# A change to a kernel

A Trainium2 kernel in raw Bass for eight cores. Each change is traced through the code before it is run; then its result is given, and at the end why.

## The inputs

From the reference program:

~~~python
kernel_name = 'mk_decoder_preln_d2_seqx_r4_160f4c'
~~~

The reference program's inputs, by name, type and shape, before any split over the cores:

~~~text
x: float32 [8, 256, 256]
ctx_768: float32 [8, 256, 192]
mask_BxS2_bk0: bool [8, 256]
L0_attn_in_proj_w: float32 [1024, 256]
L0_attn_conv_w: float32 [512, 4]
L0_attn_conv_b: float32 [512]
L0_attn_x_proj_w: float32 [96, 512]
L0_attn_dt_proj_w: float32 [512, 64]
L0_attn_dt_proj_b: float32 [512]
L0_attn_A_log: float32 [512, 16]
L0_attn_D: float32 [512]
L0_attn_conv_w_b: float32 [512, 4]
L0_attn_conv_b_b: float32 [512]
L0_attn_x_proj_w_b: float32 [96, 512]
L0_attn_dt_proj_w_b: float32 [512, 64]
L0_attn_dt_proj_b_b: float32 [512]
L0_attn_A_b_log: float32 [512, 16]
L0_attn_D_b: float32 [512]
L0_attn_out_proj_w: float32 [256, 512]
L0_xattn_ln1_g: float32 [256]
L0_xattn_ln1_b: float32 [256]
L0_xattn_ln2_g: float32 [192]
L0_xattn_ln2_b: float32 [192]
L0_xattn_Wq: float32 [256, 256]
L0_xattn_bq: float32 [256]
L0_xattn_Wk: float32 [192, 256]
L0_xattn_bk: float32 [256]
L0_xattn_Wv: float32 [192, 256]
L0_xattn_bv: float32 [256]
L0_xattn_Wo: float32 [256, 256]
L0_xattn_bo: float32 [256]
L0_ffn_weight: float32 [256, 256]
L1_attn_W_DQ: float32 [256, 32]
L1_attn_b_DQ: float32 [32]
L1_attn_W_UQ: float32 [32, 1024]
L1_attn_b_UQ: float32 [1024]
L1_attn_W_DKV: float32 [256, 32]
L1_attn_b_DKV: float32 [32]
L1_attn_W_UK: float32 [32, 1024]
L1_attn_b_UK: float32 [1024]
L1_attn_W_UV: float32 [32, 1024]
L1_attn_b_UV: float32 [1024]
L1_attn_W_QR: float32 [32, 256]
L1_attn_b_QR: float32 [256]
L1_attn_W_KR: float32 [256, 32]
L1_attn_b_KR: float32 [32]
L1_attn_W_O: float32 [1024, 256]
L1_attn_b_O: float32 [256]
L1_xattn_ln_x_g: float32 [192]
L1_xattn_ln_x_b: float32 [192]
L1_xattn_ln_l_g: float32 [256]
L1_xattn_ln_l_b: float32 [256]
L1_xattn_qn_g: float32 [64]
L1_xattn_kn_g: float32 [64]
L1_xattn_Wq: float32 [256, 256]
L1_xattn_Wkv: float32 [512, 192]
L1_xattn_Wlkv: float32 [512, 256]
L1_xattn_Wo: float32 [256, 256]
L1_xattn_bo: float32 [256]
L1_ffn_U1: float32 [256, 64]
L1_ffn_V1: float32 [64, 1024]
L1_ffn_b1: float32 [1024]
L1_ffn_U2: float32 [1024, 64]
L1_ffn_V2: float32 [64, 256]
L1_ffn_b2: float32 [256]
~~~

## The kernel

This version passes the check below. Parts that the changes do not touch are left out, as marked.

~~~python
from contextlib import ExitStack
import concourse.bass as bass
from concourse import mybir
F32 = mybir.dt.float32
U8 = mybir.dt.uint8
BF16 = mybir.dt.bfloat16
ALU = mybir.AluOpType
ACT = mybir.ActivationFunctionType
AX_X = mybir.AxisListType.X
P = 128
NCORES = 8
SEQ, DM = 256, 256
T = SEQ // P
EPS = 1e-5
BANK = 512
DIN, NSTATE, TAPS, RANK = 512, 16, 4, 64
CH = DIN // P
W = CH * SEQ
PAD = TAPS - 1
ROW = PAD + SEQ + PAD
XD = RANK + 2 * NSTATE
ONES_ROW = XD
C_CONVW, C_CONVB, C_D, C_ALOG = 0, CH * TAPS, CH * TAPS + CH, CH * TAPS + 2 * CH
# ... lines 24 to 33 left out
NH, DK, LAT, ROPE = 8, 128, 32, 32
KEYW = LAT + ROPE + 1
QROW = 64
DH = 64
H1 = DM // DH
FF, LR = 1024, 64
MASKED = -1e30
PAIRS = NH // 2
QUADS = PAIRS + H1
COLS = {}
# ... lines 44 to 59 left out
GROUPS = {"head": HEAD, "inproj": INPROJ, "proj": PROJ, "context": CONTEXT, "layers": LAYERS}
# ... lines 61 to 78 left out
def carve(region, shapes):
    views, at = {}, 0
    for name, shape in shapes:
        n = columns(shape)
        view = region[0:shape[0], at:at + n]
        if len(shape) == 3:
            view = view.rearrange("p (a b) -> p a b", a=shape[1])
        elif len(shape) == 4:
            view = view.rearrange("p (a b c) -> p a b c", a=shape[1], b=shape[2])
        views[name] = view
        at += n
    return views
def chunks(ap):
# ... lines 92 to 98 stand in the diff
    decay_ready inject_ready injected scanned c_mm read_dve read_pool y_summed
    spare_mm spare_saved gate_ready gated gated_turned gated_act gated_dve k1c_mm k1c_saved v1c_saved k1c_turned k1c_t_saved outproj_mm
# ... lines 101 to 110 stand in the diff
        def sb(name, shape, dt=F32):
            return stack.enter_context(nc.sbuf_tensor(name, shape, dt))
        s = {n: stack.enter_context(nc.semaphore(n)) for n in SEMAPHORES}
        region = {g: sb(f"{g}_sb", [P, group_columns(g)]) for g in GROUPS}
        w = {}
        for g, shapes in GROUPS.items():
            w.update(carve(region[g], shapes))
        ident, cols, in_x, in_z, xp_w, dt_w, out_w = (w[n] for n in "ident cols in_x in_z xp_w dt_w out_w".split())
        lcols, ctx_sb, wk0, wv0, wq0, wq0t, wo0, wkv1 = (w[n] for n in "lcols ctx wk0 wv0 wq0 wq0t wo0 wkv1".split())
        wf, w_dq, w_kv, uq_t, uk_t, uv_t, w_o, fold_q = (w[n] for n in "wf w_dq w_kv uq_t uk_t uv_t w_o fold_q".split())
        wq1, wlkv1, wo1, u1, v1w, u2, v2w = (w[n] for n in "wq1 wlkv1 wo1 u1 v1w u2 v2w".split())
        rows = sb("rows", [P, NROWS])
        mask_u8 = sb("mask_u8", [1, SEQ], U8)
# ... lines 124 to 137 left out
        xdbl = sb("xdbl", [P, 2, SEQ])
        bt = sb("bt", [P, 2, T, 2 * NSTATE])
        b_region = sb("b_region", [P, NSTATE * SEQ])
# ... lines 141 to 154 left out
        gated = inject[:, 1, :].rearrange("p (t c k) -> p t c k", t=T, c=CH)
# ... lines 156 to 159 left out
        c_norm = sb("c_norm", [P, T, DC])
        c0_t = sb("c0_t", [P, 2, SEQ])
        c1_t = sb("c1_t", [P, 2, SEQ])
        context_kv = carve(sb("context_kv", [P, 4 * SEQ]), (("k0_t", (P, 2, SEQ)), ("v0_t", (P, 2, SEQ))))
# ... lines 164 to 170 stand in the diff
        g_sc = sb("g_sc", [P, 2])
        qb = sb("qb", [P, 2])
        kb_row = sb("kb_row", [1, SEQ])
        k1c = sb("k1c", [P, T, DM])
# ... lines 175 to 180 left out
        var = sb("var_sb", [P, T])
        rstd = sb("rstd_sb", [P, T])
        scales = sb("scales", [P, 4])
        after_soft = {**carve(soft_region, (("buv_rep", (P, NH, P)), ("k_sq", (P, T * DM)))),
# ... lines 185 to 197 stand in the diff
        ckvn = sb("ckvn", [P, T, LAT])
        v1 = sb("v1", [P, 4, DM])
        k_ss = sb("k_ss_sb", [P, 4 * T])
        ms = sb("ms_sb", [P, 2, 4 * T])
        rms = sb("rms_sb", [P, 2, 4 * T])
        q_rms = rms[:, 1, :].rearrange("p (t h) -> p t h", t=T)
        ps = stack.enter_context(nc.psum_tensor("ps", [P, 8 * BANK], F32))
        BK = [ps[:, BANK * i:BANK * (i + 1)] for i in range(8)]
        D = [ps[:, 2 * BANK * i:2 * BANK * (i + 1)] for i in range(4)]
        Y, INJECT = D[0], [D[1], D[2]]
        DT = [D[0], D[2]]
        CB, SPARE = BK[6], BK[7]
# ... lines 210 to 216 stand in the diff
        c_dram = nc.dram_tensor("c_scratch", [2, NPOOL, SEQ], F32, kind="Internal").ap()
        c_in = [[s[f"c_{way}_{g}"] for g in range(len(C_GROUPS))] for way in ("first", "second")]
        def col(name, c=0, n=P):
            at = COLS[name][0] + c
            return lcols[0:n, at:at + 1]
        def row(name, n=DM):
            return rows[:, ROWS[name]:ROWS[name] + n]
        def half(ap, h):
            return ap[:, h * BANK:(h + 1) * BANK]
# ... lines 226 to 235 left out
        def _(sp):
            sp.dma_start(x_sb[:, :, :], dram["x"].rearrange("p (t d) -> p t d", t=T)).then_inc(s["x_in"], 16)
            for g in ("head", "inproj", "proj", "context"):
                sp.dma_start(region[g][:, :], dram[g]).then_inc(s[f"{g}_in"], 16)
# ... lines 240 to 257 left out
        def _(pool):
# ... lines 259 to 324 left out
            pool.tensor_tensor(buv_rep[:, :, :], ones[:, :].unsqueeze(1).broadcast_to([P, NH, P]),
                               lcols[:, COLS["buv"][0]:COLS["buv"][0] + NH].unsqueeze(2).broadcast_to([P, NH, P]), ALU.mult).then_inc(s["buv_rep"], 1)
# ... lines 327 to 330 left out
            def add_bias(n, name):
                pool.wait_ge(s["normed"], T * n + T)
                pool.tensor_tensor(x_sb[:, :, :], x_sb[:, :, :], row(name).unsqueeze(1).broadcast_to([P, T, DM]), ALU.add).then_inc(s["x_biased"], 1)
            def rms_root(k):
                pool.wait_ge(s["ms"], k + 1)
                pool.tensor_tensor(rms[:, k, :], ms[:, k, :], half_c[:, 0:4 * T], ALU.pow).then_inc(s["rms"], 1)
# ... lines 337 to 342 left out
            inverse_root(2)
            pool.wait_ge(s["bias_folded"], 1)
            add_bias(2, "bo")
            inverse_root(3)
# ... lines 347 to 352 stand in the diff
        def _(act):
# ... lines 354 to 360 stand in the diff
                               scale=cols[:, d, C_CONVW + TAPS * c:C_CONVW + TAPS * c + 1]).then_inc(s["conv_first"], 1)
            def conv_silu(d, c):
                act.wait_ge(s["conv_sum"], d * CH + c + 1)
                act.activation(xc[d][:, c, :], xc[d][:, c, :], ACT.Silu).then_inc(s["xc_ready"], 1)
# ... lines 365 to 367 left out
            for c in range(CH):
# ... lines 369 to 376 left out
            act.activation(xdbl[0:XD, 0, :], BK[6][0:XD, 0:SEQ], ACT.Copy).then_inc(s["xdbl_saved"], 1)
# ... lines 378 to 380 left out
            def soft_exp(d, h):
                act.wait_ge(s["sp_abs"], 2 * d + h + 1)
                act.activation(half(soft[d]["exp"], h), half(soft[d]["abs"], h), ACT.Exp, scale=-1.0).then_inc(s["sp_exp"], 1)
# ... lines 384 to 406 left out
            def spare(name):
# ... lines 408 to 416 left out
                elif name in ("k0", "v0"):
                    dst, bias = {"k0": (k0_t, "bk"), "v0": (v0_t, "bv")}[name]
# ... lines 419 to 435 left out
            for step in range(STEPS):
                d, n = divmod(step, NSTATE)
                lo, hi = (1, SEQ) if d == 0 else (0, SEQ - 1)
# ... lines 439 to 448 left out
                for c in range(CH):
                    at = c * NSTATE + state_of(step)
                    if n == 0 and c % 2 == 0:
                        act.wait_ge(s["delta_ready"], 2 * d + c // 2 + 1)
                    last = act.activation(chunks(decay[step % DBUF])[:, c, lo:hi], chunks(delta[d])[:, c, lo:hi], ACT.Exp,
                                          scale=a_neg[:, d, at:at + 1])
                    if step == 0 and c % 2:
# ... lines 456 to 458 left out
                        copy(du_t[0][:, :, 2 * h * P:(2 * h + 2) * P], half(D[1], h).rearrange("p (t e) -> p t e", t=T)).then_inc(s["du_t_saved"], 1)
# ... lines 460 to 462 left out
            act.activation(tern[:, 0, :], wf.rearrange("p c n -> p (c n)"), ACT.Abs, accum_out=scales[:, 0:1]).then_inc(s["abs_done"], 1)
            spare("ternary")
            act.wait_ge(s["gated_turned"], 1)
            copy(gated[:, 0, :, :].rearrange("p c k -> p (c k)"), half(D[2], 0)).then_inc(s["gated_act"], 1)
            act.wait_ge(s["k1c_mm"], 1)
            copy(k1c[:, :, :].rearrange("p t d -> p (t d)"), SPARE)
            act.activation(c_sq[:, :], SPARE, ACT.Square).then_inc(s["k1c_saved"], 1)
            def turned(n, g=None, b=None):
                act.wait_ge(s["turned"], T * n + 1)
                if g is None:
                    act.activation(x_t[:, :, 0:P], BK[4][:, 0:2 * P].rearrange("p (c k) -> p c k", c=2), ACT.Copy).then_inc(s["turned_act"], 1)
                else:
                    act.activation(x_t[:, 0, 0:P], BK[4][:, 0:P], ACT.Identity, scale=col(g), bias=col(b))
                    act.activation(x_t[:, 1, 0:P], BK[4][:, P:2 * P], ACT.Identity, scale=col(g, 1), bias=col(b, 1)).then_inc(s["turned_act"], 1)
# ... lines 477 to 491 stand in the diff
            turned(0)
            for c in range(T):
                act.wait_ge(s["max0"], c + 1)
                act.activation(pe_[:, 0, c * SEQ:(c + 1) * SEQ], BK[c][:, 0:SEQ], ACT.Exp,
                               bias=negm[:, 0, c:c + 1], accum_out=rsum[:, c, 0:1]).then_inc(s["exp0"], 1)
            act.wait_ge(s["p0_turned"], 1)
            act.activation(p_t[:, 0, 0:SEQ], BK[6][:, 0:SEQ], ACT.Copy).then_inc(s["p0_act"], 1)
            act.wait_ge(s["k1c_mm"], 2)
            copy(v1[:, 0:2, :].rearrange("p t d -> p (t d)"), BK[4]).then_inc(s["v1c_saved"], 1)
            turned(1)
            act.wait_ge(s["k1c_turned"], 1)
            copy(k1_t[:, :, 0:SEQ], SPARE.rearrange("p (c k) -> p c k", c=2)).then_inc(s["k1c_t_saved"], 1)
            act.wait_ge(s["fold_mm"], 2)
            prod = BK[2][QROW:QROW + LAT + 1, 0:NH * (LAT + 1)].rearrange("p (h n) -> p h n", h=NH)
            act.activation(fold_v[:, :, :].rearrange("p c n -> p (c n)"), BK[6], ACT.Copy).then_inc(s["fold_saved"], 1)
            turned(2)
            act.activation(fold_q[QROW:QROW + LAT + 1, :, 0:LAT], prod[:, :, 0:LAT], ACT.Copy).then_inc(s["fold_saved"], 1)
            act.activation(fold_q[QROW:QROW + LAT + 1, :, KEYW - 1:KEYW], prod[:, :, LAT:LAT + 1], ACT.Copy).then_inc(s["fold_saved"], 1)
            act.wait_ge(s["cq_mm"], 1)
            act.activation(cq[QROW:QROW + LAT, :], BK[1][QROW:QROW + LAT, 0:SEQ], ACT.Identity,
                           bias=lcols[QROW:QROW + LAT, COLS["bdq"][0]:COLS["bdq"][0] + 1]).then_inc(s["cq_saved"], 1)
            def head_saved(q):
                act.wait_ge(s["head_mm"], q + 1)
                act.activation(qh[:, 2 * q:2 * q + 2, :], half(D[3], q % 2).rearrange("p (h n) -> p h n", h=2), ACT.Copy,
                               scale=sc_mla).then_inc(s["head_saved"], 1)
            def quad_turned(quad):
                act.wait_ge(s["p_turned"], quad + 1)
                if quad >= 2:
                    act.wait_ge(s["pv_mm"], quad - 1)
                act.activation(p_t[:, quad % 2, 0:BANK], turned_in(quad)[:, 0:BANK], ACT.Copy).then_inc(s["pt_act"], 1)
# ... lines 522 to 524 left out
            exps(0, D[0], 4, SEQ)
            head_saved(2)
            exps(1, D[1], 4, SEQ)
            head_saved(3)
            for q in range(PAIRS):
                quad_turned(q)
                if q + 2 < PAIRS:
                    exps(q + 2, D[q % 2], 4, SEQ)
            heads_out(PAIRS)
            turned(3, "lnl_g", "lnl_b")
# ... lines 535 to 555 stand in the diff
            for i, m in enumerate(H_CHUNKS):
                act.wait_ge(s["h_mm"], i + 1)
                act.activation(h_sb[:, m, :], H_BANKS[i][:, 0:SEQ], ACT.Gelu_apprx_tanh,
                               bias=col("b1", m)).then_inc(s["gelu"], 1)
            act.wait_ge(s["qt_mm"], 1)
            act.activation(qt5[:, :], BK[2][:, SEQ:2 * SEQ], ACT.Copy).then_inc(s["qt_saved"], 1)
        @block.tensor
        def _(pe):
            def rows_times(dst, src_t, weight, lo=0, n=DM, kp=(P, P)):
# ... lines 565 to 575 left out
            spin = ones[:, :].bitcast(BF16)
            def keep_warm(n, bank):
                for _ in range(n):
                    pe.matmul(bank[:, 0:SEQ], spin[:, 0:P], spin, start=True, stop=True, skip_group_check=True)
            def turn_rows(banks, src, width=DM):
                for c in range(2):
                    n = min(P, width - c * P)
                    for t in range(T):
                        at = c * SEQ if banks[0] is banks[1] else 0
                        last = pe.transpose(banks[c][0:n, at + t * P:at + (t + 1) * P], src[:, t, c * P:c * P + n], ident[:, :])
                return last
            pe.wait_ge(s["consts"], 2)
            keep_warm(22, BK[6])
            pe.wait_ge(s["head_in"], 16)
            for c in range(2):
                for t in range(T):
                    pe.wait_ge(s["m_normed"], t + 1)
                    last = pe.transpose(BK[6 + c][:, t * P:(t + 1) * P], m_norm[:, t, c * P:(c + 1) * P], ident[:, :])
# ... lines 594 to 600 stand in the diff
                last.then_inc(s["inproj_mm"], 1)
            for t in range(T):
                for c in range(2):
                    last = pe.matmul(half(Y, t), norm_t[:, c, t * P:(t + 1) * P], in_z[:, c, :], start=c == 0, stop=c == 1)
                last.then_inc(s["z_mm"], 1)
            def x_proj(d):
                if d:
                    pe.wait_ge(s["xdbl_saved"], d)
                for c in range(CH):
                    pe.wait_ge(s["xc_ready"], d * CH + c + 1)
# ... lines 611 to 614 left out
            def b_turned(d):
# ... lines 616 to 618 left out
                for t in range(T):
                    at = (d * T + t) * 2 * NSTATE
                    last = pe.transpose(SPARE[:, at:at + 2 * NSTATE], xdbl[RANK:RANK + 2 * NSTATE, d, t * P:(t + 1) * P],
                                        ident[RANK:RANK + 2 * NSTATE, RANK:RANK + 2 * NSTATE])
                last.then_inc(s["bt_mm"], 1)
# ... lines 624 to 630 stand in the diff
                    last = dt_proj(DT[0][:, c * SEQ:(c + 1) * SEQ], 0, c)
                last.then_inc(s["dt_mm"], 1)
            b_turned(0)
# ... lines 634 to 670 left out
            def c_row(step):
# ... lines 672 to 674 left out
                at = RANK + NSTATE + state_of(step)
# ... lines 676 to 769 left out
            for t in range(T):
                tile_turned(0, t)
                for c in range(2):
                    last = pe.matmul(BK[t][:, 0:SEQ], x_t[:, c, t * P:(t + 1) * P], gq_t[:, c, :], start=False, stop=c == 1,
                                     skip_group_check=True)
# ... lines 775 to 799 left out
            for h in range(NH):
                at = h % 4 * LAT
# ... lines 802 to 804 left out
            for h in range(NH):
                at = h * (LAT + 1)
# ... lines 807 to 829 left out
            pe.wait_ge(s["bias_folded"], 1)
            for t in range(T):
# ... lines 832 to 835 left out
                if t == T - 1:
                    last_q.then_inc(s["cq_mm"], 1)
                    last.then_inc(s["kk_mm"], 1)
            def head(q):
                if q >= 2:
                    pe.wait_ge(s["head_saved"], q - 1)
                for hh in range(2):
                    last = pe.matmul(half(D[3], q % 2)[:, hh * SEQ:(hh + 1) * SEQ], fold_q[QROW:QROW + LAT + 1, 2 * q + hh, :], cq[QROW:QROW + LAT + 1, :], start=True, stop=True)
                last.then_inc(s["head_mm"], 1)
            def score(q):
                if q >= 2:
                    pe.wait_ge(s["pexp"], 4 * (q - 1))
                pe.wait_ge(s["head_saved"], q + 1)
                for c in range(T):
                    for hh in range(2):
                        at = (c * 2 + hh) * SEQ
                        last = pe.matmul(D[q % 2][:, at:at + SEQ], qh[:, 2 * q + hh, c * P:(c + 1) * P], kk[:, :], start=True, stop=True)
                    last.then_inc(s["scored"], 1)
            def turn_p(quad, n, keys):
                if turned_in(quad) is not TB:
                    pe.wait_ge(s["pexp"], quad_rows(quad))
                    keep_warm(3, turned_in(quad))
                elif quad:
# ... lines 859 to 869 stand in the diff
                    pe.wait_ge(s["head_saved"], PAIRS)
                pe.wait_ge(s["pt_dve"], q + 1)
                pe.wait_ge(s["pt_act"], q + 1)
                for kc in range(2):
                    for hh in range(2):
                        h = 2 * q + hh
                        at = h % 4 * LAT
                        last = pe.matmul(BK[6 + h // 4][at:at + LAT, 0:SEQ], ckvn[:, kc, :],
                                         p_t[:, q % 2, (hh * 2 + kc) * SEQ:(hh * 2 + kc + 1) * SEQ], start=kc == 0, stop=kc == 1)
                last.then_inc(s["pv_mm"], 1)
            def attend(turn_quad, score_quad, values_quad, n):
                for q in range(n):
                    if q + 2 < n:
                        score_quad(q + 2)
                    turn_quad(q)
                    if q:
                        values_quad(q - 1)
                values_quad(n - 1)
            def heads_out(k, weight):
                pe.wait_ge(s["o_act"], k + 1)
                pe.wait_ge(s["o_dve"], k + 1)
                for t in range(T):
                    for c in range(2):
                        last = pe.matmul(BK[2 + t][:, 0:DM], o_t[:, c, t * P:(t + 1) * P], weight[:, c, :], start=c == 0, stop=c == 1)
                    last.then_inc(s["out1_mm"], 1)
            keep_warm(2, BK[0])
            pe.wait_ge(s["cq_saved"], 1)
            pe.wait_ge(s["kones"], 3)
            pe.wait_ge(s["fold_saved"], 3)
            head(0)
            head(1)
            pe.wait_ge(s["kk_saved"], 1)
            for t in range(T):
                last = pe.transpose(BK[5][:, t * LAT:(t + 1) * LAT], kk[0:LAT, t * P:(t + 1) * P], ident[0:LAT, 0:LAT])
            last.then_inc(s["ckvn_mm"], 1)
            pe.wait_ge(s["x_added"], 3 * T)
            score(0)
            score(1)
            head(2)
            head(3)
# ... lines 910 to 956 stand in the diff
                    pe.wait_ge(s["pexp"], quad_rows(PAIRS + 3))
                pe.wait_ge(s["pt_dve"], quad + 1)
                pe.wait_ge(s["pt_act"], quad + 1)
                at = h % 2 * DH
                for kc in range(4):
# ... lines 962 to 985 stand in the diff
            keep_warm(2, BK[2])
            for t in range(T):
                tile_turned(4, t)
                for c in range(2):
                    last = pe.matmul(BK[2][:, t * P:(t + 1) * P], u1[:, c, :], x_t[:, c, t * P:(t + 1) * P], start=c == 0, stop=c == 1)
# ... lines 991 to 993 left out
            for i, m in enumerate(H_CHUNKS):
                if i == FF // P - 1:
                    pe.wait_ge(s["gelu"], 1)
                at = i % 2 * LR
                pe.matmul(H_BANKS[i][:, 0:SEQ], v1w[at:at + LR, i // 2 * P:(i // 2 + 1) * P], p5_t[at:at + LR, :],
                          start=True, stop=True).then_inc(s["h_mm"], 1)
            for i, m in enumerate(H_CHUNKS):
                if i % 2 == 0:
                    pe.wait_ge(s["gelu"], i + 2)
                at = i % 2 * LR
                last = pe.matmul(BK[2][at:at + LR, SEQ:2 * SEQ], u2[:, m, :], h_sb[:, m, :], start=i < 2, stop=i >= FF // P - 2)
            last.then_inc(s["qt_mm"], 1)
            pe.wait_ge(s["qt_saved"], 1)
            for t in range(T):
# ... lines 1008 to 1014 stand in the diff
            dve.wait_ge(s["x_in"], 16)
            for t in range(T):
                dve.bn_stats(m_stats[:, t, :], x_sb[:, t, :]).then_inc(s["m_stats"], 1)
# ... lines 1018 to 1021 left out
            dve.tensor_scalar(m_var[:, :], m_moments[:, :, 1], EPS, None, ALU.add).then_inc(s["m_var"], 1)
            dve.wait_ge(s["m_rstd"], 1)
            for t in range(T):
                dve.tensor_scalar(m_norm[:, t, :], x_sb[:, t, :], m_moments[:, t, 0:1], m_rstd[:, t:t + 1],
                                  ALU.subtract, ALU.mult).then_inc(s["m_normed"], 1)
# ... lines 1027 to 1029 left out
            def conv(d, c, pair):
                for k in range(1, TAPS):
                    at = PAD * 2 - k if d else k
# ... lines 1033 to 1040 left out
            def strip(d, k):
                at = SEQ - 1 if d else 0
# ... lines 1043 to 1079 left out
                    dve.tensor_scalar(a_neg[:, :, :], a_exp[:, :, :], -1.0, None, ALU.mult).then_inc(s["a_ready"], 1)
# ... lines 1081 to 1115 left out
            for step in range(STEPS):
# ... lines 1117 to 1122 left out
                if step == 2:
# ... lines 1124 to 1127 left out
                    dve.tensor_scalar(c_var[:, :], c_moments[:, :, 1], EPS, None, ALU.add).then_inc(s["c_var"], 1)
                    dve.tensor_scalar(g_sc[:, :], lcols[:, COLS["ln1_g"][0]:COLS["ln1_g"][0] + 2], sc_attn0, None, ALU.mult).then_inc(s["gq_scaled"], 1)
                if step == 4:
                    dve.wait_ge(s["c_rstd"], 1)
                    for t in range(T):
                        dve.tensor_scalar(c_norm[:, t, :], ctx_sb[:, t, :], c_moments[:, t, 0:1], c_rstd[:, t:t + 1],
                                          ALU.subtract, ALU.mult).then_inc(s["c_normed"], 1)
# ... lines 1135 to 1137 left out
            for t in range(T):
                k = STEPS - 1
                dve.tensor_tensor(chunks(readout[:, k % RO, :])[:, :, t * P:(t + 1) * P], chunks(state[k % HBUF])[:, :, t * P:(t + 1) * P],
                                  CB[:, t * P:(t + 1) * P].unsqueeze(1).broadcast_to([P, CH, P]), ALU.mult).then_inc(s["read_dve"], 1)
            dve.wait_ge(s["gate_ready"], 2)
            for t in range(T):
                dve.wait_ge(s["y_summed"], STEPS + t)
                dve.scalar_tensor_tensor(out=half(gated_t, t), in0=half(Y, t), scalar=0.5, in1=half(gate, t), op0=ALU.mult,
                                         op1=ALU.mult).then_inc(s["gated"], 1)
            dve.wait_ge(s["gated_turned"], 2)
            dve.tensor_copy(gated[:, 1, :, :].rearrange("p c k -> p (c k)"), half(D[2], 1)).then_inc(s["gated_dve"], 1)
            dve.memset(kk[LAT + ROPE:P, :], 0.0).then_inc(s["kones"], 1)
            dve.memset(cq[QROW + LAT:QROW + LAT + 1, :], 1.0).then_inc(s["kones"], 1)
# ... lines 1151 to 1159 stand in the diff
                twice = n in (0, 3)
                def normed(t):
                    dve.wait_ge(s["rstd"], T * n + t + 1)
                    dve.tensor_scalar(nrm[:, t, :], x_sb[:, t, :], moments[:, t, 0:1], rstd[:, t:t + 1], ALU.subtract,
                                      ALU.mult).then_inc(s["normed"], 1)
                for t in range(T):
                    if add is not None:
                        add(t)
# ... lines 1168 to 1176 left out
                    dve.tensor_scalar(var[:, t:t + 1], moments[:, t, 1:2], 1.0 + EPS if twice else 1.0, EPS * EPS if twice else EPS,
                                      ALU.mult, ALU.add).then_inc(s["var"], 1)
                normed(1)
            def adder(banks, name, done=0):
                def add(t):
# ... lines 1182 to 1198 left out
            dve.tensor_scalar(scales[:, 1:2], scales[:, 1:2], 1.0 / (DM * DM), EPS, ALU.mult, ALU.max).then_inc(s["scale_step"], 1)
            dve.wait_ge(s["scale_step"], 1)
            dve.tensor_scalar(scales[:, 2:3], scales[:, 1:2], 0.5, None, ALU.mult).then_inc(s["scale_step"], 1)
            dve.tensor_scalar(scales[:, 3:4], scales[:, 1:2], -0.5, None, ALU.mult).then_inc(s["scale_step"], 1)
# ... lines 1203 to 1207 left out
            dve.tensor_scalar(tern[:, 1, :], flat, scales[:, 2:3], scales[:, 1:2], ALU.is_gt, ALU.mult).then_inc(s["tern_step"], 1)
            dve.tensor_scalar(tern[:, 2, :], flat, scales[:, 3:4], scales[:, 1:2], ALU.is_lt, ALU.mult).then_inc(s["tern_step"], 1)
# ... lines 1210 to 1212 left out
            dve.reciprocal(rinv[:, :, 0:1], rsum[:, :, 0:1]).then_inc(s["rinv0"], 1)
            dve.wait_ge(s["c_rms"], 1)
            k_heads = k1c[:, :, :].rearrange("p t (h d) -> p (t h) d", d=DH)
            dve.tensor_tensor(k_heads, k_heads, c_rms[:, :].unsqueeze(2).broadcast_to([P, 4 * T, DH]), ALU.mult).then_inc(s["k1c_normed"], 1)
            dve.wait_ge(s["tern_step"], 2)
            dve.tensor_tensor(flat, tern[:, 1, :], tern[:, 2, :], ALU.subtract).then_inc(s["tern_ready"], 1)
            dve.wait_ge(s["rinv0"], 1)
            dve.wait_ge(s["x_biased"], 1)
            def add_scaled(t):
                dve.wait_ge(s["out0_mm"], t + 1)
                dve.scalar_tensor_tensor(out=x_sb[:, t, :], in0=BK[2 + t][:, 0:DM], scalar=rinv[:, t, 0:1], in1=x_sb[:, t, :],
                                         op0=ALU.mult, op1=ALU.add).then_inc(s["x_added"], 1)
# ... lines 1225 to 1227 left out
            dve.wait_ge(s["fold_mm"], 3)
            dve.wait_ge(s["rows_in"], 16)
            dve.tensor_tensor(row("bo"), BK[3][:, 0:DM], row("bo"), ALU.add).then_inc(s["bias_folded"], 1)
            turned(2)
            dve.wait_ge(s["kk_mm"], 1)
            dve.wait_ge(s["kones"], 3)
            dve.tensor_scalar(kk[0:LAT + ROPE, :], BK[3][0:LAT + ROPE, 0:SEQ], col("bkv", 0, LAT + ROPE), None, ALU.add).then_inc(s["kk_saved"], 1)
# ... lines 1235 to 1262 stand in the diff
                dve.tensor_copy(o_t[:, 1, :], BK[7][:, 0:SEQ]).then_inc(s["o_dve"], 1)
            def quad_turned(quad):
                dve.wait_ge(s["p_turned"], quad + 1)
                if quad >= 2:
                    dve.wait_ge(s["pv_mm"], quad - 1)
                dve.tensor_copy(p_t[:, quad % 2, BANK:2 * BANK], turned_in(quad)[:, BANK:2 * BANK]).then_inc(s["pt_dve"], 1)
            quad_max(0, D[0], 4)
            quad_max(1, D[1], 4)
            quad_norm(0, 4, SEQ)
# ... lines 1272 to 1276 left out
            quad_norm(2, 4, SEQ)
            quad_norm(3, 4, SEQ)
            quad_turned(2)
            quad_turned(3)
            heads_summed(PAIRS)
            dve.wait_ge(s["x_biased"], 2)
            layernorm(3, adder(BK[2:4], "out1_mm"))
            turned(3, "lnl_g", "lnl_b")
            dve.wait_ge(s["k_sq"], 1)
# ... lines 1286 to 1309 stand in the diff
            heads_summed(QUADS)
            dve.wait_ge(s["x_biased"], 3)
            layernorm(4, adder(BK[2:4], "out1_mm", T))
            turned(4)
            dve.wait_ge(s["x_biased"], 4)
            add = adder(BK[4:6], "y_mm")
            for t in range(T):
                add(t)
def quad_rows(quads):
    return 4 * quads if quads <= PAIRS else 4 * PAIRS + 2 * (quads - PAIRS)
# ... lines 1320 to 1393 left out
~~~

## The check

Each version is built for the chip and then run in the instruction-level simulator with its race detector on. The run must end, and the outputs must be finite and agree with the reference within bounds. A version can fail by a data race, a semaphore race, a deadlock, NaN or inf, wrong values, a read of memory that it has not written, or a refusal by the build. The simulator fills memory that was never written with NaN and refuses most reads of bytes that still belong to an earlier tile.

## Change 1, to the kernel above

~~~diff
--- before.py
+++ after.py
@@ -92,7 +92,7 @@
     return ap.rearrange("p (c l) -> p c l", c=CH)
 SEMAPHORES = """x_in head_in inproj_in proj_in context_in layers_in rows_in mask_in
     c_first_0 c_first_1 c_first_2 c_second_0 c_second_1 c_second_2 c_stored out_stored
-    consts pads ones_row diag_ready a_exped a_ready
+    consts pads diag_ready a_exped a_ready
     m_stats m_moments m_var m_rstd m_normed m_turned norm_t_saved
     inproj_mm z_mm conv_first conv_step conv_sum xc_ready xproj_mm xdbl_saved
     bt_mm bt_saved du_turned du_t_saved dt_mm sp_abs sp_exp sp_w sp_corr sp_diff sp_ln delta_ready du_ready strip
@@ -101,10 +101,10 @@
     c_stats c_moments c_var c_rstd c_normed gq_scaled c_ss c_ms c_rms k1c_normed
     stats moments var rstd normed turned turned_act turned_dve
     score0 max0 exp0 rinv0 p0_turned p0_act p0_dve out0_mm x_biased x_added ffn0_mm
-    buv_rep fold_mm fold_saved bias_folded abs_done scale_step tern_step tern_ready mask_ready kones
-    cq_mm cq_saved kk_mm kk_saved ckvn_mm ckvn_saved head_mm head_saved scored maxed max_scaled pexp rinv p_normed p_turned
-    pt_act pt_dve pv_mm o_act o_dve out1_mm heads_made
-    k1l_mm q1_mm v1l_mm v1l_saved k_sq q_sq qss_mm k_ss ms rms k1l_normed k1l_turned q1_saved k1l_act k1l_dve
+    buv_rep fold_mm fold_saved bias_folded abs_done scale_step tern_step tern_ready head_consts kones
+    cq_mm cq_saved kk_mm kk_saved ckvn_mm ckvn_saved head_mm head_saved scored maxed max_scaled pexp rinv p_normed p_normed_pool p_turned
+    pt_act pt_dve pv_mm o_act o_dve out1_mm
+    k1l_mm q1_mm v1l_mm v1l_act v1l_dve k_sq q_sq qss_mm k_ss ms rms k1l_normed k1l_turned q1_saved k1l_act k1l_dve
     gamma_ready p5_mm p5_saved h_mm gelu qt_mm qt_saved y_mm""".split()
 def decoder_kernel(nc, dram):
     with ExitStack() as stack:
@@ -164,7 +164,7 @@
         after_diag = carve(xc_region, (("gq_t", (P, 2, SEQ)), ("vo", (P, T, DM))))
         after_inproj = carve(region["inproj"], (("k1_t", (P, 2, 2 * SEQ)),))
         du_t = [region["inproj"][:, d * W:(d + 1) * W].rearrange("p (t e) -> p t e", t=T) for d in range(2)]
-        after_xproj = carve(region["proj"], (("fold_v", (P, 2, DM)), ("q1_sq", (P, 2, SEQ)), ("mask", (P, SEQ // 2))))
+        after_xproj = carve(region["proj"], (("fold_v", (P, 2, DM)), ("q1_sq", (P, 2, SEQ)), ("mask", (P, SEQ))))
         k0_t, v0_t, gq_t, vo = context_kv["k0_t"], context_kv["v0_t"], after_diag["gq_t"], after_diag["vo"]
         k1_t, fold_v, q1_sq, mask = (after_inproj["k1_t"], *(after_xproj[n] for n in ("fold_v", "q1_sq", "mask")))
         mask_row = mask[0:1, :].bitcast(BF16)
@@ -185,13 +185,14 @@
                       **carve(soft_region[:, 3 * W:], (("tern", (P, 3, 2 * DM)), ("k_n", (P, T, DM))))}
         tern, buv_rep, k_sq, k_n = (after_soft[n] for n in "tern buv_rep k_sq k_n".split())
         after_scan = {**carve(delta_region, (("pe", (P, 2, 1024)), ("p_t", (P, 2, 1024)))),
-                      **carve(b_region, (("h", (P, FF // P, SEQ)), ("qh", (P, NH, SEQ))))}
+                      **carve(b_region, (("h", (P, FF // P, SEQ)), ("qh", (P, NH, SEQ)))),
+                      **carve(b_region[:, FF // P * SEQ:], (("pe_late", (P, 2, 1024)),))}
         after_sums = carve(ro_region, (("nrm", (P, T, DM)), ("x_t", (P, 2, SEQ)), ("cq", (P, SEQ)), ("kk", (P, SEQ)), ("o_t", (P, 2, SEQ)),
                                        ("q1_t", (P, 2, SEQ)), ("p5_t", (P, SEQ)), ("qt5", (P, SEQ))))
         nrm, x_t, cq, kk, o_t, q1_t, p5_t, qt5 = (after_sums[n] for n in "nrm x_t cq kk o_t q1_t p5_t qt5".split())
-        pe_, p_t, h_sb, qh = (after_scan[n] for n in "pe p_t h qh".split())
+        pe_, p_t, h_sb, qh, pe_late = (after_scan[n] for n in "pe p_t h qh pe_late".split())
         gamma = sb("gamma", [P, 1])
-        negm = sb("negm", [P, 2, 4])
+        negm = sb("negm", [P, H1, 4])
         rsum = sb("rsum", [P, T, NH])
         rinv = sb("rinv_sb", [P, T, NH])
         heads_01 = sb("heads_01", [P, 2])
@@ -210,7 +211,11 @@
         xpad = [BK[2 + c][:, 0:ROW] for c in range(CH)]
         TB = D[2]
         def turned_in(quad):
-            return {PAIRS - 1: D[0], QUADS - 1: D[1]}.get(quad, TB)
+            return {PAIRS - 1: D[0], PAIRS + 1: HEAD_BANKS[1], PAIRS + 3: HEAD_BANKS[3]}.get(quad, TB)
+        def pexp_of(quad):
+            return pe_[:, quad % 2, :] if quad < PAIRS + 2 else pe_late[:, quad % 2, :]
+        def negm_of(quad):
+            return negm[:, quad % 2 if quad < PAIRS else quad - PAIRS, :]
         HEAD_BANKS = (D[0], D[1], D[3], D[0])
         H_CHUNKS = [i // 2 + FF // P // 2 * (i % 2) for i in range(FF // P)]
         H_BANKS = [BK[i] for i in (0, 1, 3, 4, 5, 6, 7, 0)]
@@ -347,6 +352,12 @@
             rms_root(0)
             rms_root(1)
             add_bias(3, "bo1")
+            for head in range(H1 - 1):
+                quad = PAIRS + head
+                pool.wait_ge(s["rinv"], quad + 1)
+                for t in range(T):
+                    p_row = pexp_of(quad)[:, t * 2 * SEQ:(t + 1) * 2 * SEQ]
+                    pool.tensor_scalar(p_row, p_row, rinv[:, t, head:head + 1], 1.0, ALU.mult, ALU.mult).then_inc(s["p_normed_pool"], 1)
             inverse_root(4)
             add_bias(4, "b2")
         @block.scalar
@@ -354,7 +365,7 @@
             act.preload_act_table(ACT.Silu)
             act.wait_ge(s["m_turned"], 1)
             act.activation(norm_t[:, 0, :], BK[6][:, 0:SEQ], ACT.Copy).then_inc(s["norm_t_saved"], 1)
-            act.wait_ge(s["pads"], 2 * CH)
+            act.wait_ge(s["pads"], 2 * CH + 1)
             def conv_first(d, c):
                 at = PAD * 2 if d else 0
                 act.activation(xc[d][:, c, :], xpad[c][:, at:at + SEQ], ACT.Identity, bias=cols[:, d, C_CONVB + c:C_CONVB + c + 1],
@@ -477,15 +488,15 @@
             def exps(quad, sp, n, keys):
                 if quad >= PAIRS:
                     act.wait_ge(s["max_scaled"], quad - PAIRS + 1)
-                if quad >= 2:
+                if 2 <= quad < PAIRS + 2:
                     act.wait_ge(s["p_turned"], quad - 1)
                 for r in range(n):
                     if quad < PAIRS:
                         act.wait_ge(s["maxed"], T * quad + r // 2 + 1)
                     c, h = (r // 2, 2 * quad + r % 2) if quad < PAIRS else (r, quad - PAIRS)
                     scale = 1.0 if quad < PAIRS else q_rms[:, c, h:h + 1]
-                    act.activation(pe_[:, quad % 2, r * keys:(r + 1) * keys], sp[:, r * keys:(r + 1) * keys], ACT.Exp, scale=scale,
-                                   bias=negm[:, quad % 2, r:r + 1], accum_out=rsum[:, c, h:h + 1]).then_inc(s["pexp"], 1)
+                    act.activation(pexp_of(quad)[:, r * keys:(r + 1) * keys], sp[:, r * keys:(r + 1) * keys], ACT.Exp, scale=scale,
+                                   bias=negm_of(quad)[:, r:r + 1], accum_out=rsum[:, c, h:h + 1]).then_inc(s["pexp"], 1)
             def heads_out(quads):
                 act.wait_ge(s["pv_mm"], quads)
                 act.activation(o_t[:, 0, :], BK[6][:, 0:SEQ], ACT.Copy).then_inc(s["o_act"], 1)
@@ -535,21 +546,20 @@
             act.wait_ge(s["k1l_mm"], 1)
             act.activation(k_sq[:, :], BK[6], ACT.Square).then_inc(s["k_sq"], 1)
             act.wait_ge(s["q1_mm"], 1)
-            act.wait_ge(s["gamma_ready"], 1)
-            act.activation(q1_t[:, :, :].rearrange("p c n -> p (c n)"), BK[7], ACT.Copy, scale=gamma[:, 0:1]).then_inc(s["q1_saved"], 1)
             act.activation(q1_sq[:, :, :].rearrange("p c n -> p (c n)"), BK[7], ACT.Square).then_inc(s["q_sq"], 1)
             act.wait_ge(s["v1l_mm"], 1)
-            act.activation(v1[:, 2, :], BK[4][:, 0:DM], ACT.Copy).then_inc(s["v1l_saved"], 1)
+            act.activation(v1[:, 2, :], BK[4][:, SEQ:2 * SEQ], ACT.Copy).then_inc(s["v1l_act"], 1)
             act.wait_ge(s["k1l_turned"], 1)
             act.activation(k1_t[:, 0, SEQ:2 * SEQ], BK[4][:, 0:SEQ], ACT.Copy).then_inc(s["k1l_act"], 1)
             exps(PAIRS, HEAD_BANKS[0], 2, 2 * SEQ)
             exps(PAIRS + 1, HEAD_BANKS[1], 2, 2 * SEQ)
-            for q in range(H1):
-                quad_turned(PAIRS + q)
-                if q + 2 < H1:
-                    exps(PAIRS + q + 2, HEAD_BANKS[q + 2], 2, 2 * SEQ)
+            exps(PAIRS + 2, HEAD_BANKS[2], 2, 2 * SEQ)
+            quad_turned(PAIRS)
+            exps(PAIRS + 3, HEAD_BANKS[3], 2, 2 * SEQ)
+            for h in range(1, H1):
+                quad_turned(PAIRS + h)
+            heads_out(QUADS)
             act.preload_act_table(ACT.Gelu_apprx_tanh)
-            heads_out(QUADS)
             turned(4)
             act.wait_ge(s["p5_mm"], 1)
             act.activation(p5_t[:, :], BK[2][:, 0:SEQ], ACT.Copy).then_inc(s["p5_saved"], 1)
@@ -594,7 +604,7 @@
                 last.then_inc(s["m_turned"], 1)
             pe.wait_ge(s["inproj_in"], 16)
             pe.wait_ge(s["norm_t_saved"], 2)
-            pe.wait_ge(s["pads"], 2 * CH)
+            pe.wait_ge(s["pads"], 2 * CH + 1)
             for m in range(CH):
                 for c in range(2):
                     last = pe.matmul(xpad[m][:, PAD:PAD + SEQ], in_x[:, c, m * P:(m + 1) * P], norm_t[:, c, :], start=c == 0, stop=c == 1)
@@ -624,7 +634,6 @@
             pe.wait_ge(s["proj_in"], 16)
             x_proj(0)
             pe.wait_ge(s["xdbl_saved"], 1)
-            pe.wait_ge(s["ones_row"], 1)
             pe.wait_ge(s["gate_ready"], 2)
             for h in range(2):
                 for c in range(2 * h, 2 * h + 2):
@@ -859,11 +868,16 @@
                     pe.wait_ge(s["pt_dve"], quad)
                     pe.wait_ge(s["pt_act"], quad)
                 for r in range(n):
-                    pe.wait_ge(s["p_normed"], quad_rows(quad) + r + 1)
+                    if PAIRS <= quad < QUADS - 1:
+                        pe.wait_ge(s["p_normed_pool"], (quad - PAIRS) * n + r + 1)
+                    elif quad == QUADS - 1:
+                        pe.wait_ge(s["p_normed"], quad_rows(PAIRS) + r + 1)
+                    else:
+                        pe.wait_ge(s["p_normed"], quad_rows(quad) + r + 1)
                     c, hh = r // (n // 2), r % (n // 2)
                     for kc in range(keys // P):
                         at = (hh * (keys // P) + kc) * SEQ + c * P
-                        last = pe.transpose(turned_in(quad)[:, at:at + P], pe_[:, quad % 2, r * keys + kc * P:r * keys + (kc + 1) * P], ident[:, :])
+                        last = pe.transpose(turned_in(quad)[:, at:at + P], pexp_of(quad)[:, r * keys + kc * P:r * keys + (kc + 1) * P], ident[:, :])
                 last.then_inc(s["p_turned"], 1)
             def values(q):
                 if q == 0:
@@ -910,47 +924,57 @@
             pe.wait_ge(s["ckvn_saved"], 1)
             attend(lambda q: turn_p(q, 4, SEQ), score, values, PAIRS)
             heads_out(0, fold_v)
+            def mask_rows(heads):
+                for c in range(T):
+                    for h in heads:
+                        pe.matmul(HEAD_BANKS[h][:, c * BANK:(c + 1) * BANK], spin[0:1, 1::2], mask_row, start=True, stop=False, skip_group_check=True)
+            def score1(heads, lo, hi):
+                for c in range(T):
+                    for h in heads:
+                        at = h % 2 * DH
+                        last = pe.matmul(HEAD_BANKS[h][:, c * BANK + lo:c * BANK + hi], q1_t[at:at + DH, h // 2, c * P:(c + 1) * P],
+                                         k1_t[at:at + DH, h // 2, lo:hi], start=False, stop=True, skip_group_check=True)
+                        if hi > SEQ and c == T - 1:
+                            last.then_inc(s["scored"], 1)
             keep_warm(16, BK[4])
             turn(3)
-            keep_warm(2, BK[2])
             pe.wait_ge(s["x_added"], 4 * T)
+            pe.wait_ge(s["head_consts"], 2)
+            mask_rows((0, 1))
             for t in range(T):
                 tile_turned(3, t)
                 for c in range(2):
                     last = pe.matmul(BK[6][:, t * DM:(t + 1) * DM], x_t[:, c, t * P:(t + 1) * P], wlkv1[:, c, 0:DM], start=c == 0, stop=c == 1)
             last.then_inc(s["k1l_mm"], 1)
             cols_times(BK[7], wq1, x_t).then_inc(s["q1_mm"], 1)
-            def score1(heads, keys):
-                lo = 0 if keys == "context" else SEQ
-                for c in range(T):
-                    for h in heads:
-                        at = h % 2 * DH
-                        last = pe.matmul(HEAD_BANKS[h][:, c * BANK + lo:c * BANK + lo + SEQ], q1_t[at:at + DH, h // 2, c * P:(c + 1) * P],
-                                         k1_t[at:at + DH, h // 2, lo:lo + SEQ], start=True, stop=keys == "latents", skip_group_check=True)
-                        if keys == "latents" and c == T - 1:
-                            last.then_inc(s["scored"], 1)
-                    if keys == "context":
-                        for h in heads:
-                            pe.matmul(HEAD_BANKS[h][:, c * BANK:c * BANK + SEQ], spin[0:1, 1::2], mask_row, start=False, stop=True, skip_group_check=True)
-            def latent_values(dst, t):
+            for t in range(T):
                 for c in range(2):
-                    last = pe.matmul(dst[:, 0:DM], x_t[:, c, t * P:(t + 1) * P], wlkv1[:, c, DM:2 * DM], start=c == 0, stop=c == 1)
+                    last = pe.matmul(BK[4 + t][:, SEQ:2 * SEQ], x_t[:, c, t * P:(t + 1) * P], wlkv1[:, c, DM:2 * DM], start=c == 0, stop=c == 1)
                 last.then_inc(s["v1l_mm"], 1)
-            latent_values(BK[4], 0)
+            pe.wait_ge(s["head_consts"], 4)
+            pe.wait_ge(s["q_sq"], 1)
             pe.wait_ge(s["q1_saved"], 1)
-            pe.wait_ge(s["mask_ready"], 1)
-            score1((0,), "context")
-            pe.wait_ge(s["k1l_normed"], 1)
-            pe.wait_ge(s["v1l_saved"], 1)
-            turn_rows(BK[4:6], k_n).then_inc(s["k1l_turned"], 1)
-            pe.wait_ge(s["heads_made"], 2)
-            pe.wait_ge(s["q_sq"], 1)
             for t in range(T):
                 for c in range(2):
                     at = (t * 2 + c) * 2
                     last = pe.matmul(BK[7][:, at:at + 2], q1_sq[:, c, t * P:(t + 1) * P], heads_01[:, :], start=True, stop=True)
             last.then_inc(s["qss_mm"], 1)
+            score1((0, 1), 0, SEQ)
+            pe.wait_ge(s["k1l_normed"], 1)
+            pe.wait_ge(s["v1l_act"], 1)
+            pe.wait_ge(s["v1l_dve"], 1)
+            turn_rows(BK[4:6], k_n).then_inc(s["k1l_turned"], 1)
             keep_warm(2, BK[6])
+            pe.wait_ge(s["k1l_act"], 1)
+            score1((0, 1), SEQ, 2 * SEQ)
+            pe.wait_ge(s["ms"], 2)
+            pe.wait_ge(s["k1l_dve"], 1)
+            mask_rows((2,))
+            score1((2,), 0, 2 * SEQ)
+            keep_warm(8, BK[4])
+            pe.wait_ge(s["pexp"], quad_rows(PAIRS + 1))
+            mask_rows((3,))
+            score1((3,), 0, 2 * SEQ)
             def values1(h):
                 quad = PAIRS + h
                 if h == 0:
@@ -962,24 +986,11 @@
                     last = pe.matmul(BK[6 + h // 2][at:at + DH, 0:SEQ], v1[:, kc, h * DH:(h + 1) * DH],
                                      p_t[:, quad % 2, kc * SEQ:(kc + 1) * SEQ], start=kc == 0, stop=kc == 3)
                 last.then_inc(s["pv_mm"], 1)
-            pe.wait_ge(s["k1l_act"], 1)
-            pe.wait_ge(s["k1l_dve"], 1)
-            score1((0,), "latents")
-            score1((1,), "context")
-            score1((1,), "latents")
-            latent_values(BK[4], 1)
-            def score_both(h):
-                if h == 2:
-                    pe.wait_ge(s["ms"], 2)
-                else:
-                    pe.wait_ge(s["pexp"], quad_rows(PAIRS + 1))
-                score1((h,), "context")
-                score1((h,), "latents")
-            def turn_head(h):
-                if h == 0:
-                    pe.wait_ge(s["v1l_saved"], 2)
+            for h in range(H1):
                 turn_p(PAIRS + h, 2, 2 * SEQ)
-            attend(turn_head, score_both, values1, H1)
+                if h:
+                    values1(h - 1)
+            values1(H1 - 1)
             heads_out(1, wo1)
             keep_warm(16, BK[4])
             turn(4)
@@ -1008,7 +1019,7 @@
                 pe.matmul(BK[4 + t][:, 0:DM], qt5[:, t * P:(t + 1) * P], v2w[:, :], start=True, stop=True).then_inc(s["y_mm"], 1)
         @block.vector
         def _(dve):
-            dve.memset(xdbl[ONES_ROW:ONES_ROW + 1, :, :], 1.0).then_inc(s["ones_row"], 1)
+            dve.memset(xdbl[ONES_ROW:ONES_ROW + 1, :, :], 1.0).then_inc(s["pads"], 1)
             for c in range(CH):
                 dve.memset(xpad[c][:, 0:PAD], 0.0).then_inc(s["pads"], 1)
                 dve.memset(xpad[c][:, PAD + SEQ:ROW], 0.0).then_inc(s["pads"], 1)
@@ -1151,9 +1162,10 @@
             dve.wait_ge(s["kones"], 1)
             dve.memset(kk[LAT + ROPE:KEYW, :], 1.0).then_inc(s["kones"], 1)
             dve.wait_ge(s["mask_in"], 16)
-            dve.tensor_scalar(mask_row, mask_u8[:, :], 1.0, -MASKED, ALU.subtract, ALU.mult).then_inc(s["mask_ready"], 1)
+            dve.tensor_scalar(mask_row[:, 0:SEQ], mask_u8[:, :], 1.0, -MASKED, ALU.subtract, ALU.mult).then_inc(s["head_consts"], 1)
+            dve.memset(mask_row[:, SEQ:2 * SEQ], 0.0).then_inc(s["head_consts"], 1)
             for hh in range(2):
-                dve.tensor_reduce(heads_01[:, hh:hh + 1], ident[:, hh * DH:(hh + 1) * DH], AX_X, ALU.add).then_inc(s["heads_made"], 1)
+                dve.tensor_reduce(heads_01[:, hh:hh + 1], ident[:, hh * DH:(hh + 1) * DH], AX_X, ALU.add).then_inc(s["head_consts"], 1)
             dve.scalar_tensor_tensor(out=gamma[:, :], in0=col("qn"), scalar=sc_attn1, in1=col("kn"), op0=ALU.mult,
                                      op1=ALU.mult).then_inc(s["gamma_ready"], 1)
             def layernorm(n, add=None):
@@ -1235,28 +1247,31 @@
             dve.wait_ge(s["ckvn_mm"], 1)
             dve.tensor_copy(ckvn[:, :, :].rearrange("p t d -> p (t d)"), BK[5][:, 0:T * LAT]).then_inc(s["ckvn_saved"], 1)
             def quad_max(quad, sp, n):
-                if quad >= 2:
+                if 2 <= quad < PAIRS:
                     dve.wait_ge(s["pexp"], quad_rows(quad - 1))
                 if quad < PAIRS:
                     for c in range(T):
                         dve.wait_ge(s["scored"], T * quad + c + 1)
                         rows_ = half(sp, c).rearrange("p (r k) -> p r k", k=SEQ)
-                        dve.tensor_reduce(negm[:, quad % 2, 2 * c:2 * c + 2], rows_, AX_X, ALU.max, negate=True).then_inc(s["maxed"], 1)
+                        dve.tensor_reduce(negm_of(quad)[:, 2 * c:2 * c + 2], rows_, AX_X, ALU.max, negate=True).then_inc(s["maxed"], 1)
                 else:
                     head = quad - PAIRS
                     dve.wait_ge(s["scored"], T * PAIRS + head + 1)
-                    dve.tensor_reduce(negm[:, quad % 2, 0:n], sp.rearrange("p (r k) -> p r k", r=n), AX_X, ALU.max, negate=True).then_inc(s["maxed"], 1)
+                    dve.tensor_reduce(negm_of(quad)[:, 0:n], sp.rearrange("p (r k) -> p r k", r=n), AX_X, ALU.max, negate=True).then_inc(s["maxed"], 1)
                     dve.wait_ge(s["maxed"], T * PAIRS + head + 1)
                     dve.wait_ge(s["rms"], 2)
-                    dve.tensor_tensor(negm[:, quad % 2, 0:T], negm[:, quad % 2, 0:T], q_rms[:, :, head], ALU.mult).then_inc(s["max_scaled"], 1)
-            def quad_norm(quad, n, keys):
+                    dve.tensor_tensor(negm_of(quad)[:, 0:T], negm_of(quad)[:, 0:T], q_rms[:, :, head], ALU.mult).then_inc(s["max_scaled"], 1)
+            def quad_inverse(quad):
                 lo, hi = (2 * quad, 2 * quad + 2) if quad < PAIRS else (quad - PAIRS, quad - PAIRS + 1)
                 dve.wait_ge(s["pexp"], quad_rows(quad + 1))
                 dve.reciprocal(rinv[:, :, lo:hi], rsum[:, :, lo:hi]).then_inc(s["rinv"], 1)
+                return lo
+            def quad_norm(quad, n, keys):
+                lo = quad_inverse(quad)
                 dve.wait_ge(s["rinv"], quad + 1)
                 for r in range(n):
                     c, h = r // (n // 2), lo + r % (n // 2)
-                    p_row = pe_[:, quad % 2, r * keys:(r + 1) * keys]
+                    p_row = pexp_of(quad)[:, r * keys:(r + 1) * keys]
                     dve.tensor_scalar(p_row, p_row, rinv[:, c, h:h + 1], None, ALU.mult).then_inc(s["p_normed"], 1)
             def heads_summed(quads):
                 dve.wait_ge(s["pv_mm"], quads)
@@ -1286,24 +1301,27 @@
             dve.tensor_reduce(k_ss[:, :], k_sq[:, :].rearrange("p (a d) -> p a d", d=DH), AX_X, ALU.add).then_inc(s["k_ss"], 1)
             dve.wait_ge(s["k_ss"], 1)
             dve.tensor_scalar(ms[:, 0, :], k_ss[:, :], 1.0 / DH, 1e-16, ALU.mult, ALU.max).then_inc(s["ms"], 1)
+            dve.wait_ge(s["q1_mm"], 1)
+            dve.wait_ge(s["gamma_ready"], 1)
+            dve.tensor_scalar(q1_t[:, :, :].rearrange("p c n -> p (c n)"), BK[7], gamma[:, 0:1], None, ALU.mult).then_inc(s["q1_saved"], 1)
             dve.wait_ge(s["rms"], 1)
             dve.tensor_tensor(k_n[:, :, :].rearrange("p t (h d) -> p (t h) d", d=DH), BK[6].rearrange("p (a d) -> p a d", d=DH),
                               rms[:, 0, :].unsqueeze(2).broadcast_to([P, 4 * T, DH]), ALU.mult).then_inc(s["k1l_normed"], 1)
+            dve.wait_ge(s["v1l_mm"], 2)
+            dve.tensor_copy(v1[:, 3, :], BK[5][:, SEQ:2 * SEQ]).then_inc(s["v1l_dve"], 1)
+            dve.wait_ge(s["qss_mm"], 1)
+            dve.tensor_scalar(ms[:, 1, :], BK[7][:, 0:4 * T], 1.0 / DH, 1e-16, ALU.mult, ALU.max).then_inc(s["ms"], 1)
             dve.wait_ge(s["k1l_turned"], 1)
             dve.tensor_copy(k1_t[:, 1, SEQ:2 * SEQ], BK[5][:, 0:SEQ]).then_inc(s["k1l_dve"], 1)
-            dve.wait_ge(s["qss_mm"], 1)
-            dve.tensor_scalar(ms[:, 1, :], BK[7][:, 0:4 * T], 1.0 / DH, 1e-16, ALU.mult, ALU.max).then_inc(s["ms"], 1)
             quad_max(PAIRS, HEAD_BANKS[0], 2)
             quad_max(PAIRS + 1, HEAD_BANKS[1], 2)
-            dve.wait_ge(s["v1l_mm"], 2)
-            dve.tensor_copy(v1[:, 3, :], BK[4][:, 0:DM]).then_inc(s["v1l_saved"], 1)
-            quad_norm(PAIRS, 2, 2 * SEQ)
+            quad_inverse(PAIRS)
             quad_max(PAIRS + 2, HEAD_BANKS[2], 2)
-            quad_norm(PAIRS + 1, 2, 2 * SEQ)
+            quad_inverse(PAIRS + 1)
+            quad_max(PAIRS + 3, HEAD_BANKS[3], 2)
             quad_turned(PAIRS)
-            quad_max(PAIRS + 3, HEAD_BANKS[3], 2)
+            quad_inverse(PAIRS + 2)
             quad_turned(PAIRS + 1)
-            quad_norm(PAIRS + 2, 2, 2 * SEQ)
             quad_norm(PAIRS + 3, 2, 2 * SEQ)
             quad_turned(PAIRS + 2)
             quad_turned(PAIRS + 3)
~~~

### Trace

1. The diff, in order.
- Semaphores: `ones_row`, `mask_ready`, `heads_made`, `v1l_saved` go. `head_consts`, `p_normed_pool`, `v1l_act`, `v1l_dve` come.
- `mask` doubles to 256 fp32 columns, 512 bf16.
- `pe_late` is carved from `b_region`, and `negm` grows to [P, 4, 4].
- `turned_in` maps quad 3 to D[0], 5 to D[1], 7 to D[0], others to D[2]. `pexp_of` and `negm_of` are new.
- Pool normalises heads 0 to 2.
- ACT and PE wait `pads` 9. `exps` has a narrower wait. `q1_t` moves from ACT to DVE. `v1` half 3 reads BK[5].
- ACT issues exps 4, 5, 6, turn 4, exps 7, turns 5 to 7.
- PE: mask matmuls open the score banks, scores follow with `start=False`, and the turn and value loop is written out.
- DVE: the ones row counts in `pads`, `head_consts` has four increments, and `quad_inverse` is split out.

2. Are the `pads` counts right? There is one memset of `xdbl` plus two per CH = 4, which gives 9. Both waiters ask for 2 * CH + 1 = 9, the full total. The removed `ones_row` wait on PE is covered by PE's earlier wait on `pads` 9.

3. Does `pe_late` fit, and what does it lie over? `b_region` has 16 * 256 = 4096 columns. `h` takes 0:2048 and `qh` takes 2048:4096. `pe_late` is 2 * 1024 at 2048:4096, so it aliases `qh`. The last reads of `qh` are the matmuls of `score(3)`. They precede `scored` 8, then the max, the exps of quad 3 and everything behind them. Exps 6 comes much later on ACT. `h_sb` does not overlap, so this place is clean.

4. `head_consts`: the mask row and the memset make 2, and the two reductions make 4, all on DVE in order. PE waits for 2 before `mask_rows` and 4 before the `heads_01` matmuls. The `proj` region's own layout is left out, so its total cannot be formed. Growth is 128 columns.

5. Score accumulation: `mask_rows((0, 1))` writes banks 0 to 3 with `start=True` over 512 columns. `score1` then adds 0:256 and 256:512 with `start=False`. The bits stay set, since matmuls in between go to BK[4] to BK[7]. Readers of BK[2] and BK[3] finished by `x_added` 8, which PE waits for. D[0], read by quad 3's turned copies, is covered through the later value matmuls. The sum is mask plus score, as it should be.

6. BK[7] after `q1_mm`: who reads it? ACT runs `act.wait_ge(s["q1_mm"], 1)` and then Square from BK[7] into `q1_sq`. DVE now runs `dve.wait_ge(s["q1_mm"], 1)`, `gamma_ready`, and `tensor_scalar(q1_t..., BK[7], ...)`. Does anything order the two? DVE's chain waits on `k_sq`, the ACT instruction before Square, and on nothing after it. `q_sq` is waited for only by PE, and ACT waits on no DVE increment before its Square. The Trainium skill's PSUM page says that ScalarE and VectorE on one bank and quadrant at once collide, reads against reads included. The two reads cover all 128 partitions of one bank, unordered. Formerly both were ACT instructions on one queue. This is a bank conflict that nothing prevents.

7. How does the new `turned_in` fit `turn_p`? The lines are `if turned_in(quad) is not TB:`, `pe.wait_ge(s["pexp"], quad_rows(quad))`, `keep_warm(3, turned_in(quad))`.
- Quad 3: D[0], wait 12. D[0] held quad 2, whose exps end at 12. Good.
- Quad 5: D[1], wait quad_rows(5) = 16 + 2 = 18. D[1] holds head 1's own scores, which exps 5 reads for `pexp` 19 and 20. At 18 only head 0's exps are done. `keep_warm` then writes D[1][:, 0:256] by three matmuls with `start=True`.

8. Is exps 5 ordered before that write some other way? PE's earlier waits are `pexp` 18 before `mask_rows((3,))`, then in `turn_p(4)` `pt_dve` 4, `pt_act` 4 and `p_normed_pool` 1 and 2. Pool gives those two after `rinv` 5. DVE's `quad_inverse(4)` gives `rinv` 5 after `pexp` 18. ACT's `quad_turned(3)` gives `pt_act` 4, before exps 4. None reaches 19 or 20. The row waits `p_normed_pool` 3 and 4, which do imply 20 through `rinv` 6, stand after `keep_warm`. So PE writes of D[1] are unordered against ACT's reads of head 1's scores. The DVE maximum of quad 5 precedes `quad_inverse(4)` on DVE, and its `maxed` wait completes it, so that read is covered. The ACT read is not.

9. Quad 7: D[0], wait quad_rows(7) = 22, while exps 7 reads D[0] for 23 and 24. Here `turn_p(6)` waited for `pt_act` 6, which comes from ACT's `quad_turned(5)`, issued after exps 7 on a strict FIFO queue. That closes quad 7, and it shows what quad 5 lacks.

10. Could the run stop first? `quad_turned(4)` needs `pv_mm` 3, already met. `quad_turned(6)` needs 5, from `values1(0)`, which PE issues after `turn_p(5)`. `turn_p(6)` needs `pt` 6, from turn 5, which needs `pv_mm` 4. Pool's loop waits `rinv` 5, 6, 7, and DVE produces them without waiting for Pool's later work. DVE's turn 4 needs `p_turned` 5, which follows `rinv` 5. For quad 7, `p_normed` runs 17 and 18, since quad_rows(4) = 16. No cycle appears.

11. Remaining places. `negm_of(4)` reuses slot 0 after DVE waited for `pexp` 16. The `v1` copies read columns 256:512 of BK[4] and BK[5], and `turn_rows` waits for both. The `heads_01` matmuls into BK[7] wait `q_sq` and `q1_saved`. `keep_warm(8, BK[4])` follows `k1l_act` and `v1l_act`. Pool's operands `pexp_of` and `rinv` are all SBUF, so they are legal for it.

12. Weighing: two accesses lack order, the ACT and DVE reads of BK[7] (step 6) and the `keep_warm` write of D[1] against exps 5 (steps 7 and 8). The BK[7] pair is met first. The second is a plain write against a read, missing on every schedule of waits. Should a late ACT meet it, values would also be wrong, but the detector should report the race before that. The forecast is a data race.

Verdict before the run: it fails with a data race (chance of passing: 10 in 100).

### Result

The version failed with a data race.

~~~text
PsumBankConflict: PSUM bank conflict (core 0): DVE READ(ps) and the earlier Activation READ(ps) both use PSUM bank 7, partitions 0-31, and nothing orders them: the earlier instruction is Activation instruction #225 and engine DVE is only synchronized with Activation instructions through #224.
Prior Instruction I-674 : ACT Activation wait:S[q1_mm]>=1 out=[dt.float32@proj_sb_set+512:[[1792, 128], [1, 512]]] in=[dt.float32@ps_set+3584:[[4096, 128], [1, 512]], 0, 1, 0] func=ActivationFunctionType.Square  update:S[q_sq]++1
Current Instruction I-2543 : DVE TensorScalarPtr wait:S[gamma_ready]>=1 out=[dt.float32@ro_region_set+2048:[[3072, 128], [1, 512]]] in=[dt.float32@ps_set+3584:[[4096, 128], [1, 512]], dt.float32@gamma_set:[[1, 128], [1, 1]]] op0=AluOpType.mult reverse0=False op1=AluOpType.bypass reverse1=False apply_transpose=False is_tensor_scalar_addr=False is_scalar_tensor_tensor=False is_tensor_tensor_scan=False negate_second_output=False  update:S[q1_saved]++1
~~~

## Trying a fix

Step 6 found it: DVE I-2543 reads bank 7 unordered against ACT Square I-674 (#225, DVE synchronized through #224). DVE must wait for `q_sq`. Steps 7 and 8 found a second fault: quad 5's `keep_warm` needs more than `pexp` 18; 20 is enough.

~~~diff
--- before.py
+++ after.py
@@ -863,5 +863,5 @@
             def turn_p(quad, n, keys):
                 if turned_in(quad) is not TB:
-                    pe.wait_ge(s["pexp"], quad_rows(quad))
+                    pe.wait_ge(s["pexp"], quad_rows(quad if quad < PAIRS else quad + 1))
                     keep_warm(3, turned_in(quad))
                 elif quad:
@@ -1303,4 +1303,5 @@
             dve.tensor_scalar(ms[:, 0, :], k_ss[:, :], 1.0 / DH, 1e-16, ALU.mult, ALU.max).then_inc(s["ms"], 1)
             dve.wait_ge(s["q1_mm"], 1)
+            dve.wait_ge(s["q_sq"], 1)
             dve.wait_ge(s["gamma_ready"], 1)
             dve.tensor_scalar(q1_t[:, :, :].rearrange("p c n -> p (c n)"), BK[7], gamma[:, 0:1], None, ALU.mult).then_inc(s["q1_saved"], 1)
~~~

`q_sq` rises when Square has finished its read, and Square waits only for `q1_mm`, so the DVE wait closes bank 7 without a cycle. Quad 3 still waits for 12, quad 5 for 20 and quad 7 for 24; ACT reaches 20 before its turned copy of quad 4 and 24 before that of quad 5. The new risk is a later bank or buffer hazard that the first stop hid, likely in left-out waits; the printed counts show none. Chance of passing: 84 in 100.

The patched version passed the check.

The pass agrees with the added order on `BK[7]`; the version was not run on a chip. The patch cures the faults: DVE reads after the Square, and `keep_warm` writes D[1] after `pexp` 20. It gives up any overlap of the two `BK[7]` reads. A wait on `q1_saved` before ACT's Square would also order them. No run tested the first hunk alone; for quad 7 its 24 repeats what `pt_act` 6 already gives.

## Why change 1 failed

The deciding rule is in the Trainium skill's PSUM page: two engines in one bank and quadrant at the same time collide, reads against reads included. The check enforces it as missing order. Before change 1, both reads were ACT instructions, and the rule is between two engines.

For the second fault the rule is that a PE write into a score bank must wait for the exps that read it. Before change 1, quad 5 turned into TB, so `keep_warm` did not touch its scores there.

A chip would be harmed where the reads overlap: the page reports status 1004 and wrong data for colliding readers. No chip run is shown.

The trace in hindsight. The trace's forecast was right, and step 6 decided it with the pair that the message names. One clause there is false: "ACT waits on no DVE increment before its Square". ACT waits on earlier DVE increments such as `maxed`; none of those printed comes at or after DVE's read of `BK[7]`. Step 5's claim that matmuls in between "go to BK[4] to BK[7]" rests partly on the left-out `tile_turned`. The second fault, steps 7 and 8, recounts correctly, but the failing run stopped at the `BK[7]` report and did not test it. The patched version lacks it. Its clean run agrees with step 10: no cycle. It does not test step 9, that 22 is enough for quad 7, because its wait there is 24; that claim rests on the printed queue order.

To carry over. When one of two accesses to a PSUM bank moves to another engine, look for an order between the two, by a semaphore or a chain of them, because the old queue order is gone and two engines in one bank and quadrant at the same time collide, even if both only read.
